# A change to a kernel

A Trainium2 kernel in raw Bass. Each change is traced through the code before it is run; then its result is given, and at the end why.

## The inputs

From the reference program:

~~~python
kernel_name = 'mk_conv_seq_d2_conv_nchw256_r4_ece2c6'
_drawn_inputs = setup_inputs
def setup_inputs(seed: int=0):
    np.random.seed(seed)
    _w = jnp.asarray
    def _rec_inputs():
        import jax
        import jax.numpy as jnp
        _gk = jax.random.key(seed)
        x = -0.000125 + 0.9999 * jax.random.normal(jax.random.fold_in(_gk, 1), (32, 64, 16, 16), jnp.float32)
        return x
    x = _rec_inputs()
    def _L0_conv_setup():
        import jax, jax.numpy as jnp
        from jax import lax
        import numpy as np
        key = jax.random.key(seed)
        k1, k2, k3 = jax.random.split(key, 3)
        B, C, H, W = (32, 64, 16, 16)
        KC, KS = (5, 5)
        x = jax.random.normal(k1, (B, C, H, W), dtype=jnp.float32)
        w_c = jax.random.normal(k2, (1, 1, KC), dtype=jnp.float32) * 0.3
        w_s = jax.random.normal(k3, (1, 2, KS, KS), dtype=jnp.float32) * 0.2
        return {'x': x, 'w_c': w_c, 'w_s': w_s}
    _L0_conv_all = _L0_conv_setup()
    _L0_conv_in = {k: v for k, v in _L0_conv_all.items() if k in ('w_c', 'w_s')}
    del _L0_conv_all
    def _L1_conv_setup():
        import math
        import jax, jax.numpy as jnp
        import numpy as np
        CHANNELS = 64
        NUM_HEADS = 4
        GROUPS = 32
        EPS = 1e-05
        key = jax.random.key(seed)
        ks = jax.random.split(key, 7)
        b, c, h, w = (8, CHANNELS, 48, 48)
        return {'x': jax.random.normal(ks[0], (b, c, h, w), dtype=jnp.float32), 'gn_w': jax.random.uniform(ks[1], (c,), dtype=jnp.float32), 'gn_b': jax.random.normal(ks[2], (c,), dtype=jnp.float32) * 0.02, 'qkv_w': jax.random.normal(ks[3], (3 * c, c), dtype=jnp.float32) * (1.0 / math.sqrt(c)), 'qkv_b': jax.random.normal(ks[4], (3 * c,), dtype=jnp.float32) * 0.02, 'proj_w': jax.random.normal(ks[5], (c, c), dtype=jnp.float32) * (1.0 / math.sqrt(c)), 'proj_b': jax.random.normal(ks[6], (c,), dtype=jnp.float32) * 0.02}
    _L1_conv_all = _L1_conv_setup()
    _L1_conv_in = {k: v for k, v in _L1_conv_all.items() if k in ('gn_w', 'gn_b', 'qkv_w', 'qkv_b', 'proj_w', 'proj_b')}
    del _L1_conv_all
    return {'x': x, 'L0_conv_w_c': _L0_conv_in['w_c'], 'L0_conv_w_s': _L0_conv_in['w_s'], 'L1_conv_gn_w': _L1_conv_in['gn_w'], 'L1_conv_gn_b': _L1_conv_in['gn_b'], 'L1_conv_qkv_w': _L1_conv_in['qkv_w'], 'L1_conv_qkv_b': _L1_conv_in['qkv_b'], 'L1_conv_proj_w': _L1_conv_in['proj_w'], 'L1_conv_proj_b': _L1_conv_in['proj_b']}
def setup_inputs(seed=0):
    import zlib
    import numpy as np
    out = dict(_drawn_inputs(seed))
    spreads = {}
    factors = {'L0_conv_w_c': 6.445,
     'L0_conv_w_s': 15.909,
     'L1_conv_gn_b': 2.963,
     'L1_conv_qkv_b': 3.23,
     'L1_conv_proj_b': 2.797}
    for name, (base, spread) in spreads.items():
        noise = np.random.default_rng([zlib.crc32(name.encode()), seed]).standard_normal(out[name].shape)
        drawn = base * np.exp(spread * noise) if base else spread * noise
        out[name] = jnp.asarray(drawn.astype(out[name].dtype))
    for name, factor in factors.items():
        out[name] = (out[name] * factor).astype(out[name].dtype)
    return out
~~~

## The kernel

This version passes the check below. Lines that stand in the diff are not repeated here, as marked.

~~~python
from contextlib import ExitStack
import concourse.bass as bass
from concourse import mybir
F32 = mybir.dt.float32
BF16 = mybir.dt.bfloat16
ALU = mybir.AluOpType
ACT = mybir.ActivationFunctionType
AX = mybir.AxisListType
P = 128
IMAGES, C, SIDE = 32, 64, 16
N = SIDE * SIDE
PAIRS = IMAGES // 2
HEADS, HD = 4, 16
TILES = N // P
KS = 5
GROUP = 4
GROUPS = PAIRS // GROUP
SLOTS = 6
# ... lines 19 to 24 stand in the diff
KPAD = SIDE * (SIDE + KS - 1)
C_DX, C_BAND = 0, KS * SIDE
C_IDENT = C_BAND + KS * P
C_MEAN = C_IDENT + P
# ... lines 29 to 35 stand in the diff
            return ctx.enter_context(nc.sbuf_tensor(name, shape, dt))
        def sem(name):
            return ctx.enter_context(nc.semaphore(name))
        bank = [ctx.enter_context(nc.psum_tensor(f"bank{i}", [P, 512], F32)) for i in range(8)]
        parts_dram = nc.dram_tensor("parts_dram", [RING, 3, 2, HD, HEADS * 2 * N], BF16).ap()
        gate_dram = nc.dram_tensor("gate_dram", [IMAGES, N], F32).ap()
        xall = sb("xall", [P, PAIRS, N])
        ycall = sb("ycall", [P, PAIRS, N])
        gate = sb("gate", [P, PAIRS, N])
        con = sb("con", [P, C_END])
        wall = sb("wall", [P, 448])
        vec = sb("vec", [P, 5])
        wrow = sb("wrow", [P, KS + 2 * KS * KS])
        ident = con[:, C_IDENT:C_IDENT + P]
        groupavg = con[:, C_GROUP:C_GROUP + P]
        identb = sb("identb", [P, P], BF16)
        ysum = sb("ysum", [P, PAIRS])
        tapprod = sb("tapprod", [P, P * KS])
        band = sb("band", [P, P])
        yscale = sb("yscale", [P, PAIRS])
        bandprod = sb("bandprod", [P, 2 * KS * SIDE * KS])
        bandrow = sb("bandrow", [P, TILES, 2, KS * SIDE])
# ... lines 58 to 64 stand in the diff
        gmv = sb("gmv", [P, 2])
        negvar = sb("negvar", [P, 1])
        vareps = sb("vareps", [P, 1])
        gna = sb("gna", [P, 1])
        gnb = sb("gnb", [P, 1])
        xn = sb("xn", [P, RING, N])
        z32 = sb("z32", [P, 2 * N])
        rest = sb("rest", [P, 2 * N])
        parts = sb("parts", [P, RING, 3, 2 * N], BF16)
        qs = sb("qs", [P, RING, HEADS, 2, N], BF16)
        ks = sb("ks", [P, RING, HEADS, 2, N], BF16)
        negmax = sb("negmax", [P, RING, HEADS, 2, TILES], BF16)
        maxrow = sb("maxrow", [16, RING, P], BF16)
        pt = sb("pt", [P, UNITS, TILES, N])
        vs = sb("vs", [P, RING, TILES, 2, HEADS, 2 * HD])
        rstd = sb("rstd", [P, 1])
        mhalf = sb("mhalf", [P, 1])
        o_tok = sb("otok", [P, 2 * N // 32, 32])
        orec = sb("orec", [P, 2 * N // 32])
        onorm = sb("onorm", [P, 2 * N])
        yo = sb("yo", [P, RING, N])
        b_qk, b_v, b_p, w_gn, b_gn = (vec[:, i:i + 1] for i in range(5))
# ... lines 87 to 92 stand in the diff
        z_bank = bank[5]
        v_psum = bank[6][:, 0:256]
# ... lines 95 to 109 stand in the diff
        gn_stat, gn_var, gn_affine = sem("gn_stat"), sem("gn_var"), sem("gn_affine")
        gs_ready, xn_ready = sem("gs_ready"), sem("xn_ready")
        z_ready, v_ready = sem("z_ready"), sem("v_ready")
        p1_ready, z32_ready = sem("p1_ready"), sem("z32_ready")
        split_step = sem("split_step")
        parts_out, stack_in = sem("parts_out"), [sem(f"stack_in{r}") for r in range(RING)]
        s_ready, max_done = sem("s_ready"), sem("max_done")
        mt_ready, mrow_ready, mrow_in = sem("mt_ready"), sem("mrow_ready"), sem("mrow_in")
        st_ready, exp_done = sem("st_ready"), sem("exp_done")
        vs_ready, pv_done = sem("vs_ready"), sem("pv_done")
        norm_step, y_ready = sem("norm_step"), sem("y_ready")
        rstd_ready = sem("rstd_ready")
        yo_ready, out_ready = sem("yo_ready"), sem("out_ready")
        stored = sem("stored")
        def wait(eng, semaphore, value):
            if not isinstance(value, int) or value > 0:
                eng.wait_ge(semaphore, value)
        def at(t, p):
# ... lines 128 to 136 stand in the diff
            with eng.Fori(0, (LOOP_TO - LOOP_FROM) // RING, 1) as laps:
                for j in range(LOOP_FROM, LOOP_FROM + RING):
                    turn(laps * RING + j, lambda d, j=j: (j + d) % RING, lambda d: True,
                         lambda d, j=j: laps + ((j + d) // RING + 1))
            peeled(range(LOOP_TO, PAIRS + BEHIND))
        block = ctx.enter_context(nc.Block())
        @block.sync
        def _(sp):
            sp.dma_start(wrow[:, :], w_rows.partition_broadcast(P)).then_inc(rows_in, 16)
            sp.dma_start(con[:, 0:C_IDENT], consts[:, 0:C_IDENT]).then_inc(con_in, 16)
            for g in range(GROUPS):
# ... lines 148 to 153 stand in the diff
            for y in range(SIDE // TILES):
                r = slice(SIDE * y, SIDE * (y + 1))
                dst = toep[r, :].rearrange("p (a c) -> p a c", c=TSTRIDE)[:, :, y * SIDE:(y + KS) * SIDE]
# ... lines 157 to 170 stand in the diff
                    sp.dma_start(qs[KQ:KQ + 1, slot(0), :, :, :].rearrange("p h a (t n) -> p (h a t) n", t=TILES),
                                 maxrow[:, slot(0), :]).then_inc(mrow_in, 16)
                if has(2):
                    r = slot(2)
                    wait(sp, parts_out, 16 * (k + 3))
                    for first, q_parts, k_part in ((0, 3, 0), (3, 2, 1), (5, 1, 2)):
                        rows = slice(first * HD, (first + q_parts) * HD)
                        src_q = parts_dram[r, 0:q_parts, 0, :, :].rearrange("s d n -> d s n")
                        src_k = parts_dram[r, k_part, 1, :, :].unsqueeze(1).broadcast_to([HD, q_parts, HEADS * 2 * N])
                        sp.dma_start(qs[rows, r, :, :, :].rearrange("p h a n -> p (h a n)"), src_q).then_inc(stack_in[r], 16)
                        sp.dma_start(ks[rows, r, :, :, :].rearrange("p h a n -> p (h a n)"), src_k).then_inc(stack_in[r], 16)
                if has(3):
                    r = slot(3)
                    wait(sp, split_step, 3 * (k + 4))
                    sp.dma_start(parts_dram[r].rearrange("s g d (h n) -> (g d h) s n", h=HEADS), parts[:, r, :, :]).then_inc(parts_out, 16)
                if has(-2):
                    wait(sp, out_ready, k - 1)
                    if isinstance(k, int):
                        dst = out[2 * (k - 2):2 * (k - 1)].rearrange("i c n -> (i c) n")
# ... lines 190 to 214 stand in the diff
                    wait(pool, split_step, 3 * (k + 3))
                    nc.gpsimd.tensor_tensor(rest[:, :], z32[:, :], parts[:, r, 0, :], ALU.subtract).then_inc(split_step, 1)
                    wait(pool, split_step, 3 * (k + 3) + 1)
# ... lines 218 to 236 stand in the diff
                act.wait_ge(ys_ready, g + 1)
# ... lines 238 to 249 stand in the diff
                        wait(act, st_ready, UNITS * k + u - LEAD + 1)
                        if u == 0:
                            wait(act, pv_done, 2 * (k - 1))
                        if u == LEAD:
                            wait(act, pv_done, 2 * k - 1)
                        nc.scalar.activation(pt[:, (u + LEAD) % UNITS, :, :].rearrange("p t n -> p (t n)"), st_bank[u % 2][:, :],
                                             ACT.Exp, scale=SCALE).then_inc(exp_done, 1)
                    if u == 0 and has(0):
                        wait(act, mt_ready, k + 1)
                        nc.scalar.copy(maxrow[:, slot(0), :], mt_psum).then_inc(mrow_ready, 1)
                    if u == 1 and has(3):
                        wait(act, z_ready, k + 4)
                        wait(act, parts_out, 16 * k)
                        nc.scalar.activation(parts[:, slot(3), 0, :], z_bank[:, :], ACT.Identity, bias=b_qk).then_inc(p1_ready, 1)
                    if u == 2 and has(3):
                        wait(act, split_step, 3 * (k + 2) + 1)
                        nc.scalar.activation(z32[:, :], z_bank[:, :], ACT.Identity, bias=b_qk).then_inc(z32_ready, 1)
                    if u == 5 and has(1):
                        wait(act, v_ready, k + 2)
                        nc.scalar.copy(vs[:, slot(1), :, :, :, :].rearrange("p t a h d -> p (t a h) d")[:, :, 0:HD],
                                       v_psum.rearrange("p (g d) -> p g d", d=HD)).then_inc(vs_ready, 1)
                    if u == 6 and has(-2):
                        wait(act, y_ready, k - 1)
                        if not has(3):
                            wait(act, out_ready, k - 5)
                        nc.scalar.activation(yo[:, slot(-2), :], y_psum, ACT.Identity, bias=pbias[:, 0:1]).then_inc(yo_ready, 1)
# ... lines 276 to 283 stand in the diff
            dve.wait_ge(con_in, 16)
            rows = 2 * KS
            dx_mask = con[:, C_DX:C_DX + SIDE * KS].rearrange("p (x d) -> p x d", d=KS).unsqueeze(1).broadcast_to([P, rows, SIDE, KS])
# ... lines 287 to 309 stand in the diff
                    nc.vector.tensor_reduce(maps[:, :, 1, 2 * p:2 * p + 2],
# ... lines 311 to 316 stand in the diff
            def turn(k, slot, has, lap):
                def gn_stats(i):
                    p = k + 5
                    if i == 0:
                        wait(dve, x1_ready, p + 1)
                        op = nc.vector.bn_stats(bn6[:, :], at(xall, p))
                    elif i == 1:
                        op = nc.vector.bn_aggr(mv[:, :], bn6[:, :])
                    else:
                        wait(dve, gn_stat, 3 * p + 2)
                        op = nc.vector.scalar_tensor_tensor(mv[:, 1:2], mv[:, 0:1], mv[:, 0:1], mv[:, 1:2], ALU.mult, ALU.add)
                    op.then_inc(gn_stat, 1)
                def gn_group(i):
                    p = k + 4
                    if i == 0:
                        wait(dve, gs_ready, p + 1)
                        wait(dve, gn_affine, 2 * p)
                        op = nc.vector.tensor_scalar(gmv[:, :], gs_psum, -1.0, None, ALU.mult)
                    else:
                        wait(dve, gn_var, 3 * p + i)
                        if i == 1:
                            op = nc.vector.scalar_tensor_tensor(negvar[:, :], gmv[:, 0:1], gmv[:, 0:1], gmv[:, 1:2], ALU.mult, ALU.add)
                        else:
                            op = nc.vector.tensor_scalar(vareps[:, :], negvar[:, :], -1.0, EPS, ALU.mult, ALU.add)
                    op.then_inc(gn_var, 1)
                def gn_scale(i):
                    if i == 0:
                        wait(dve, rstd_ready, k + 5)
                        wait(dve, xn_ready, k + 4)
                        nc.vector.tensor_tensor(gna[:, :], rstd[:, :], w_gn, ALU.mult).then_inc(gn_affine, 1)
                    else:
                        wait(dve, gn_affine, 2 * (k + 4) + 1)
                        nc.vector.scalar_tensor_tensor(gnb[:, :], gmv[:, 0:1], gna[:, 0:1], b_gn, ALU.mult, ALU.add).then_inc(gn_affine, 1)
                def norm(i, d):
                    if i == 0:
                        wait(dve, pv_done, 2 * (k + d + 1))
                        op = nc.vector.transpose(o_tok[:, :, :].rearrange("p b c -> p (b c)"), o_bank[:, :])
                    else:
                        wait(dve, norm_step, 4 * (k + d) + i)
                        if i == 1:
                            op = nc.vector.reciprocal(orec[:, :], o_tok[:, :, HD])
                        elif i == 2:
                            op = nc.vector.tensor_tensor(o_tok[:, :, 0:HD], o_tok[:, :, 0:HD],
                                                         orec[:, :].unsqueeze(2).broadcast_to([P, 2 * N // 32, HD]), ALU.mult)
                        else:
                            op = nc.vector.transpose(onorm[:, :], o_tok[:, :, :].rearrange("p b c -> p (b c)"))
                    op.then_inc(norm_step, 1)
                for u in range(UNITS):
                    if u == 5 and has(5):
                        wait(dve, gn_stat, 3 * (k + 5) + 1)
                    if has(1):
                        wait(dve, s_ready, UNITS * (k + 1) + u + 1)
                        nc.vector.tensor_reduce(negmax[:, slot(1), u % HEADS, u // HEADS, :],
                                                s_bank[u % 2][:, :].rearrange("p (t n) -> p t n", t=TILES),
                                                AX.X, ALU.max, negate=True).then_inc(max_done, 1)
                    if u <= 2 and has(4):
# ... lines 373 to 378 stand in the diff
                        if has(4):
                            gn_scale(u - 5)
                        if has(5):
# ... lines 382 to 397 stand in the diff
                        pe.wait_ge(maps_done, 2 * (p - 1))
                    for t in range(TILES):
# ... lines 400 to 421 stand in the diff
                    a, h = u // HEADS, u % HEADS
                    wait(pe, max_done, UNITS * (k + 1) + u - 1)
                    if u == 0:
                        wait(pe, stack_in[slot(1)], lap(1) * 96)
                    for t in range(TILES):
                        mm = pe.matmul(s_bank[u % 2][:, t * N:(t + 1) * N], qs[0:KQ, slot(1), h, a, t * P:(t + 1) * P],
                                       ks[0:KQ, slot(1), h, a, :], start=True, stop=True)
                    mm.then_inc(s_ready, 1)
                def st(u):
                    d, unit = (-1, u + LEAD) if u < LEAD else (0, u - LEAD)
                    a, h = unit // HEADS, unit % HEADS
                    wait(pe, exp_done, UNITS * k + u - LEAD - 1)
                    if unit == 0:
                        wait(pe, mrow_in, 16 * (k + 1))
                    for t in range(TILES):
                        mm = pe.matmul(st_bank[u % 2][:, t * N:(t + 1) * N], ks[0:KQ + 1, slot(d), h, a, t * P:(t + 1) * P],
                                       qs[0:KQ + 1, slot(d), h, a, :], start=True, stop=True)
                    mm.then_inc(st_ready, 1)
                def pv(a, t):
                    if t == 0:
                        wait(pe, exp_done, UNITS * (k - 1) + HEADS * (a + 1))
                        if a == 0:
                            wait(pe, norm_step, 4 * (k - 2) + 1)
                            wait(pe, vs_ready, k)
                    for h in range(HEADS):
                        mm = pe.matmul(o_bank[32 * h:32 * h + 32, a * N:(a + 1) * N], vs[:, slot(-1), t, a, h, :],
                                       pt[:, HEADS * a + h, t, :], start=(t == 0), stop=(t == TILES - 1))
                    if t == TILES - 1:
                        mm.then_inc(pv_done, 1)
                def qk(a):
                    if a == 0:
                        wait(pe, xn_ready, k + 4)
                        wait(pe, z32_ready, k + 3)
                    mm = pe.matmul(z_bank[:, a * N:(a + 1) * N], w_qk[a], xn[:, slot(3), :], start=True, stop=True)
                    if a == 1:
                        mm.then_inc(z_ready, 1)
                def v():
                    wait(pe, mrow_ready, k + 1)
                    for t in range(TILES):
                        mm = pe.matmul(v_psum[:, t * P:(t + 1) * P], xn[:, slot(1), t * P:(t + 1) * P], w_v, start=True, stop=True)
                    mm.then_inc(v_ready, 1)
                def proj():
                    wait(pe, norm_step, 4 * (k - 1))
                    if has(4):
                        wait(pe, gn_var, 3 * (k + 4) + 1)
                    else:
                        wait(pe, yo_ready, k - 2)
                    for a in range(2):
                        mm = pe.matmul(y_psum[64 * a:64 * a + 64, :], w_p, onorm[:, a * N:(a + 1) * N], start=True, stop=True)
                    mm.then_inc(y_ready, 1)
                def groupstats():
                    wait(pe, gn_stat, 3 * (k + 6))
                    wait(pe, gn_var, 3 * (k + 4) + 1)
                    wait(pe, yo_ready, k - 1)
                    mm = pe.matmul(gs_psum, groupavg, mv[:, :], start=True, stop=True)
                    mm.then_inc(gs_ready, 1)
                def maxt():
                    wait(pe, max_done, UNITS * (k + 1))
                    wait(pe, vs_ready, k + 1)
                    mm = pe.transpose(mt_psum, negmax[:, slot(0), :, :, :].rearrange("p h a t -> p (h a t)"), identb[:, :])
                    mm.then_inc(mt_ready, 1)
                for u in range(UNITS):
                    if has(1):
                        s(u)
                    if has(-1 if u < LEAD else 0):
                        st(u)
                    if u == 0 and has(0):
                        maxt()
                    if u in (0, 1) and has(3):
                        qk(u)
                    if u in (2, 3) and has(-1):
                        pv(0, u - 2)
                    if u == 4 and has(1):
                        v()
                    if u == 4 and has(-2):
                        proj()
                    if u in (5, 6) and has(-1):
# ... lines 499 to 505 stand in the diff
    i, j = np.arange(P)[:, None], np.arange(P)[None, :]
    c[:, C_IDENT:C_IDENT + P] = i == j
    band = c[:, C_BAND:C_IDENT].reshape(P, P, KS)
    for d in range(KS):
        band[:, :, d] = (i // C == j // C) & (i - j + KS // 2 == d)
    c[:, C_BAND:C_IDENT] = band.reshape(P, P * KS)
    xp, d = np.arange(SIDE)[:, None], np.arange(KS)[None, :]
    for r in range(P):
# ... lines 514 to 520 stand in the diff
    from concourse.bass_utils import run_bass_kernel_spmd
    x, w_c, w_s, gn_w, gn_b, qkv_w, qkv_b, proj_w, proj_b = (np.asarray(a) for a in (
        x, L0_conv_w_c, L0_conv_w_s, L1_conv_gn_w, L1_conv_gn_b, L1_conv_qkv_w, L1_conv_qkv_b, L1_conv_proj_w, L1_conv_proj_b))
    w_rows = np.concatenate([w_c.reshape(-1), w_s[0, :, ::-1, :].reshape(-1)])
    qk = qkv_w[:2 * C].reshape(2, HEADS, HD, C).transpose(3, 0, 2, 1).reshape(C, 2 * C)
    w_all = np.zeros((P, 448), np.float32)
    w_all[0:C, 0:128] = qk
    w_all[C:P, 128:256] = qk
    w_all[0:C, 256:320] = qkv_w[2 * C:].T
    w_all[C:P, 320:384] = qkv_w[2 * C:].T
    vecs = np.zeros((P, 5), np.float32)
    vecs[:, 0] = qkv_b[:2 * C].reshape(2, HEADS, HD).transpose(0, 2, 1).reshape(-1)
    for h in range(HEADS):
        w_all[32 * h:32 * h + HD, 384:448] = proj_w[:, h * HD:(h + 1) * HD].T
        vecs[32 * h:32 * h + HD, 1] = qkv_b[2 * C + h * HD:2 * C + (h + 1) * HD]
# ... lines 536 to 542 stand in the diff
    program(nc, *args, out)
    r = run_bass_kernel_spmd(nc, [{n: np.ascontiguousarray(a) for n, a in arrays.items()}], core_ids=[0])
    return r.results[0]["out"].reshape(IMAGES, C, SIDE, SIDE)
~~~

## The check

Each version is built for the chip and then run in the instruction-level simulator with its race detector on. The run must end, and the outputs must be finite and agree with the reference within bounds. A version can fail by a data race, a semaphore race, a deadlock, NaN or inf, wrong values, a read of memory that it has not written, or a refusal by the build. The simulator fills memory that was never written with NaN and refuses most reads of bytes that still belong to an earlier tile.

## Change 1, to the kernel above

~~~diff
--- before.py
+++ after.py
@@ -19,6 +19,7 @@
 KQ = SLOTS * HD
 UNITS = 2 * HEADS
 RING = 4
+EARLY = 2
 EPS = 1e-5
 LEAD = HEADS
 SCALE = float(HD) ** -0.5
@@ -29,7 +30,7 @@
 C_GROUP = C_MEAN + 2
 C_END = C_GROUP + P
 TSTRIDE = KPAD + P
-def program(nc, x, w_rows, vecs, w_all, consts, out):
+def program(nc, x, w_rows, vecs, w_all, select, consts, out):
     ctx = ExitStack()
     with ctx:
         def sb(name, shape, dt=F32):
@@ -58,7 +59,9 @@
         toep = sb("toep", [P, 2 * TILES * TSTRIDE])
         junk = sb("junk", [P, 1])
         maps = sb("maps", [P, TILES, 2, IMAGES])
-        gate_s = sb("gate_s", [IMAGES, N])
+        gate_s = sb("gate_s", [2 * GROUP, GROUPS, N])
+        sel = sb("sel", [2 * GROUP, EARLY * P])
+        warm = sb("warm", [P, 512], BF16)
         pbias = sb("pbias", [P, 1])
         bn6 = sb("bn6", [P, 6])
         mv = sb("mv", [P, 2])
@@ -87,6 +90,7 @@
         w_qk = [wall[:, a * P:(a + 1) * P] for a in range(2)]
         w_v = wall[:, 256:384]
         w_p = wall[:, 384:448]
+        gate_bank = bank[3]
         s_bank = [bank[0], bank[1]]
         st_bank = [bank[2], bank[3]]
         o_bank = bank[4]
@@ -95,15 +99,17 @@
         mt_psum = bank[6][0:16, 320:384].bitcast(BF16)
         y_psum = bank[7][:, 0:256]
         gs_psum = bank[7][:, 0:2]
-        rows_in, con_in, ident_in, wall_in, vec_in = sem("rows_in"), sem("con_in"), sem("ident_in"), sem("wall_in"), sem("vec_in")
+        rows_in, con_in, ident_in, wall_in, vec_in, sel_in = sem("rows_in"), sem("con_in"), sem("ident_in"), sem("wall_in"), sem("vec_in"), sem("sel_in")
         x_in = [sem(f"x_in{g}") for g in range(GROUPS)]
         mhalf_ready = sem("mhalf_ready")
         identb_ready, fixed_ready = sem("identb_ready"), sem("fixed_ready")
         ysum_ready, yconv_ready, ys_ready = sem("ysum_ready"), sem("yconv_ready"), sem("ys_ready")
         yc_ready, yt_ready, maps_done = sem("yc_ready"), sem("yt_ready"), sem("maps_done")
+        warm_ready, spread_ready = sem("warm_ready"), sem("spread_ready")
         prod_ready, band_ready, toep_zero, toep_in = sem("prod_ready"), sem("band_ready"), sem("toep_zero"), sem("toep_in")
-        tap_ready, tables_ready = sem("tap_ready"), sem("tables_ready")
-        sconv_ready, gate_ready, gate_out = sem("sconv_ready"), sem("gate_ready"), sem("gate_out")
+        tapprod_ready, tap_ready, tables_ready = sem("tapprod_ready"), sem("tap_ready"), sem("tables_ready")
+        sconv_ready, gate_ready = sem("sconv_ready"), sem("gate_ready")
+        gate_out = [sem(f"gate_out{g}") for g in range(GROUPS)]
         gate_in = [sem(f"gate_in{g}") for g in range(GROUPS)]
         pb_ready, pbias_ready = sem("pb_ready"), sem("pbias_ready")
         u_ready, x1_ready = sem("u_ready"), sem("x1_ready")
@@ -128,9 +134,11 @@
             return t[:, p, :] if isinstance(p, int) else t[:, bass.ds(p, 1), :].rearrange("p a n -> p (a n)")
         AHEAD, BEHIND = 5, 2
         LOOP_FROM, LOOP_TO = 2, 10
-        def pipeline(eng, turn):
+        def pipeline(eng, turn, before):
             def peeled(turns):
                 for k in turns:
+                    if k in before:
+                        before[k]()
                     turn(k, lambda d, k=k: (k + d) % RING, lambda d, k=k: 0 <= k + d < PAIRS,
                          lambda d, k=k: (k + d) // RING + 1)
             peeled(range(-AHEAD, LOOP_FROM))
@@ -148,6 +156,7 @@
                 sp.dma_start(xall[:, g * GROUP:(g + 1) * GROUP, :],
                              x[2 * g * GROUP:2 * (g + 1) * GROUP].rearrange("(g i) c n -> (i c) g n", i=2)).then_inc(x_in[g], 16)
                 if g == 0:
+                    sp.dma_start(sel[:, :], select).then_inc(sel_in, 16)
                     sp.dma_start(con[:, C_IDENT:C_END], consts[:, C_IDENT:C_END]).then_inc(ident_in, 16)
             sp.wait_ge(toep_zero, 1)
             sp.wait_ge(band_ready, 2)
@@ -157,14 +166,24 @@
                 sp.dma_start(dst, bandrow[r, :, :, :].rearrange("p t m n -> p (t m) n")).then_inc(toep_in, 16)
             sp.dma_start(wall[:, :], w_all).then_inc(wall_in, 16)
             sp.dma_start(vec[:, :], vecs).then_inc(vec_in, 16)
-            sp.wait_ge(gate_ready, 1)
-            sp.dma_start(gate_dram, gate_s[:, :]).then_inc(gate_out, 16)
-            sp.wait_ge(gate_out, 16)
-            for g in range(GROUPS):
+            def gate_write(g):
+                sp.wait_ge(gate_ready, g + 1)
+                sp.dma_start(gate_dram[2 * g * GROUP:2 * (g + 1) * GROUP, :], gate_s[:, g, :]).then_inc(gate_out[g], 16)
+            def gate_read(g):
+                sp.wait_ge(gate_out[g], 16)
                 for a in range(2):
                     src = gate_dram[2 * g * GROUP:2 * (g + 1) * GROUP, :].rearrange("(q i) n -> i q n", i=2)[a]
                     sp.dma_start(gate[C * a:C * (a + 1), g * GROUP:(g + 1) * GROUP, :],
                                  src.unsqueeze(0).broadcast_to([C, GROUP, N])).then_inc(gate_in[g], 16)
+            def before_1():
+                gate_read(1)
+                gate_write(2)
+                gate_write(3)
+            def before0():
+                gate_read(2)
+                gate_read(3)
+            gate_write(0)
+            gate_read(0)
             def turn(k, slot, has, lap):
                 if has(0):
                     wait(sp, mrow_ready, k + 1)
@@ -190,25 +209,33 @@
                     else:
                         dst = out[bass.ds(2 * (k - 2), 2)].rearrange("i c n -> (i c) n")
                     sp.dma_start(dst, at(xall, k - 2)).then_inc(stored, 16)
-            pipeline(sp, turn)
+            pipeline(sp, turn, {-2: lambda: gate_write(1), -1: before_1, 0: before0})
             sp.wait_ge(stored, 16 * PAIRS)
         @block.gpsimd
         def _(pool):
             nc.gpsimd.memset(mhalf[:, :], -0.5).then_inc(mhalf_ready, 1)
+            nc.gpsimd.memset(warm[:, :], 0.0).then_inc(warm_ready, 1)
             nc.gpsimd.memset(toep[:, :], 0.0).then_inc(toep_zero, 1)
             pool.wait_ge(mhalf_ready, 1)
+            pool.wait_ge(rows_in, 16)
+            pool.wait_ge(con_in, 16)
+            nc.gpsimd.tensor_tensor(tapprod[:, :].rearrange("p (c d) -> p c d", d=KS),
+                                    con[:, C_BAND:C_IDENT].rearrange("p (c d) -> p c d", d=KS),
+                                    wrow[:, 0:KS].unsqueeze(1).broadcast_to([P, P, KS]), ALU.mult).then_inc(tapprod_ready, 1)
             nc.gpsimd.memset(vs[:, :, :, :, :, :].rearrange("p r t a h d -> p (r t a h) d")[:, :, HD:2 * HD], 1.0).then_inc(fixed_ready, 1)
             pool.wait_ge(fixed_ready, 1)
             nc.gpsimd.memset(ks[KQ:KQ + 1, :, :, :, :], 1.0).then_inc(fixed_ready, 1)
             pool.wait_ge(fixed_ready, 2)
             def turn(k, slot, has, lap):
-                if has(5):
+                if has(5) and not (isinstance(k, int) and k + 5 < EARLY):
+                    pool.wait_ge(x1_ready, EARLY)
                     for g in [(k + 5) // GROUP] if isinstance(k, int) else range(1, GROUPS):
                         pool.wait_ge(gate_in[g], 32)
                     nc.gpsimd.tensor_tensor(at(ycall, k + 5), at(ycall, k + 5), at(gate, k + 5), ALU.mult).then_inc(u_ready, 1)
                     pool.wait_ge(u_ready, k + 6)
                     nc.gpsimd.tensor_tensor(at(xall, k + 5), at(ycall, k + 5), at(xall, k + 5), ALU.add).then_inc(x1_ready, 1)
-                if has(3):
+                on_pool = has(3) and not (isinstance(k, int) and k + 3 == 0)
+                if on_pool:
                     r = slot(3)
                     wait(pool, p1_ready, k + 4)
                     wait(pool, z32_ready, k + 4)
@@ -218,19 +245,19 @@
                 if has(4):
                     wait(pool, gn_var, 3 * (k + 5))
                     nc.gpsimd.tensor_tensor(rstd[:, :], vareps[:, :], mhalf[:, :], ALU.pow).then_inc(rstd_ready, 1)
-                if has(3):
+                if on_pool:
                     nc.gpsimd.tensor_scalar(parts[:, r, 1, :], rest[:, :], 1.0, 0.0, ALU.mult, ALU.add).then_inc(split_step, 1)
                     wait(pool, split_step, 3 * (k + 3) + 2)
                     nc.gpsimd.tensor_tensor(parts[:, r, 2, :], rest[:, :], parts[:, r, 1, :], ALU.subtract).then_inc(split_step, 1)
                 if has(-2):
                     wait(pool, yo_ready, k - 1)
                     nc.gpsimd.tensor_tensor(at(xall, k - 2), yo[:, slot(-2), :], at(xall, k - 2), ALU.add).then_inc(out_ready, 1)
-            pipeline(pool, turn)
+            pipeline(pool, turn, {})
         @block.scalar
         def _(act):
             act.wait_ge(mhalf_ready, 1)
             nc.scalar.activation(junk[:, :], mhalf[:, :], ACT.Sigmoid).then_inc(tables_ready, 1)
-            for g in range(GROUPS):
+            def channel_gate(g):
                 act.wait_ge(yconv_ready, g + 1)
                 nc.scalar.activation(yscale[:, g * GROUP:(g + 1) * GROUP], bank[2][:, g * GROUP:(g + 1) * GROUP],
                                      ACT.Copy, scale=1.0 / N).then_inc(ys_ready, 1)
@@ -238,12 +265,22 @@
                 for p in range(g * GROUP, (g + 1) * GROUP):
                     nc.scalar.activation(ycall[:, p, :], xall[:, p, :], ACT.Sigmoid,
                                          scale=yscale[:, p:p + 1]).then_inc(yc_ready, 1)
+            def spatial_gate(g):
+                act.wait_ge(sconv_ready, g + 1)
+                nc.scalar.activation(gate_s[:, g, :], bank[4][0:2 * GROUP, 0:N], ACT.Sigmoid).then_inc(gate_ready, 1)
+            channel_gate(0)
+            channel_gate(1)
+            spatial_gate(0)
+            channel_gate(2)
+            channel_gate(3)
             act.wait_ge(ident_in, 16)
             nc.scalar.copy(identb[:, :], ident).then_inc(identb_ready, 1)
-            act.wait_ge(sconv_ready, 1)
-            nc.scalar.activation(gate_s[:, :], bank[4][0:IMAGES, 0:N], ACT.Sigmoid).then_inc(gate_ready, 1)
-            act.wait_ge(tables_ready, 1)
-            nc.scalar.activation(junk[:, :], mhalf[:, :], ACT.Exp).then_inc(tables_ready, 1)
+            act.wait_ge(pbias_ready, 1)
+            def before_2():
+                for g in range(1, GROUPS):
+                    spatial_gate(g)
+                act.wait_ge(tables_ready, 1)
+                nc.scalar.activation(junk[:, :], mhalf[:, :], ACT.Exp).then_inc(tables_ready, 1)
             def turn(k, slot, has, lap):
                 for u in range(UNITS):
                     if has(-1 if u < LEAD else 0):
@@ -276,8 +313,7 @@
                     if u == 7 and has(4):
                         wait(act, gn_affine, 2 * (k + 5))
                         nc.scalar.activation(xn[:, slot(4), :], at(xall, k + 4), ACT.Identity, bias=gnb[:, 0:1], scale=gna[:, 0:1]).then_inc(xn_ready, 1)
-            act.wait_ge(pbias_ready, 1)
-            pipeline(act, turn)
+            pipeline(act, turn, {-2: before_2})
         @block.vector
         def _(dve):
             dve.wait_ge(rows_in, 16)
@@ -287,23 +323,18 @@
             dx_w = wrow[:, KS:KS + rows * KS].rearrange("p (r d) -> p r d", d=KS).unsqueeze(2).broadcast_to([P, rows, SIDE, KS])
             nc.vector.tensor_tensor(bandprod[:, :].rearrange("p (r x d) -> p r x d", r=rows, d=KS), dx_mask, dx_w,
                                     ALU.mult).then_inc(prod_ready, 1)
-            nc.vector.tensor_tensor(tapprod[:, :].rearrange("p (c d) -> p c d", d=KS),
-                                    con[:, C_BAND:C_IDENT].rearrange("p (c d) -> p c d", d=KS),
-                                    wrow[:, 0:KS].unsqueeze(1).broadcast_to([P, P, KS]), ALU.mult).then_inc(prod_ready, 1)
             dve.wait_ge(prod_ready, 1)
-            for t in range(TILES):
-                nc.vector.tensor_reduce(bandrow[:, t, :, :].rearrange("p m n -> p (m n)"),
-                                        bandprod[:, :].rearrange("p (n d) -> p n d", d=KS), AX.X, ALU.add).then_inc(band_ready, 1)
-            dve.wait_ge(prod_ready, 2)
+            nc.vector.tensor_reduce(bandrow[:, 0, :, :].rearrange("p m n -> p (m n)"),
+                                    bandprod[:, :].rearrange("p (n d) -> p n d", d=KS), AX.X, ALU.add).then_inc(band_ready, 1)
+            dve.wait_ge(band_ready, 1)
+            nc.vector.tensor_copy(bandrow[:, 1, :, :], bandrow[:, 0, :, :]).then_inc(band_ready, 1)
+            dve.wait_ge(tapprod_ready, 1)
             nc.vector.tensor_reduce(band[:, :], tapprod[:, :].rearrange("p (c d) -> p c d", d=KS), AX.X, ALU.add).then_inc(tap_ready, 1)
             def ysums(g):
                 dve.wait_ge(x_in[g], 16)
                 nc.vector.tensor_reduce(ysum[:, g * GROUP:(g + 1) * GROUP], xall[:, g * GROUP:(g + 1) * GROUP, :],
                                         AX.X, ALU.add).then_inc(ysum_ready, 1)
-            ysums(0)
-            for g in range(GROUPS):
-                if g + 1 < GROUPS:
-                    ysums(g + 1)
+            def channel_maps(g):
                 for p in range(g * GROUP, (g + 1) * GROUP):
                     dve.wait_ge(yt_ready, p + 1)
                     product = bank[p % 2][:, 0:2 * (P + 2)].rearrange("p (t n) -> p t n", t=TILES)
@@ -311,6 +342,21 @@
                                             product[:, :, 0:P].rearrange("p t (i c) -> p t i c", c=C),
                                             AX.X, ALU.max).then_inc(maps_done, 1)
                     nc.vector.tensor_copy(maps[:, :, 0, 2 * p:2 * p + 2], product[:, :, P:P + 2]).then_inc(maps_done, 1)
+            def early_x1(p):
+                dve.wait_ge(spread_ready, p + 1)
+                nc.vector.tensor_tensor(ycall[:, p, :], ycall[:, p, :], gate_bank[:, p * N:(p + 1) * N], ALU.mult).then_inc(u_ready, 1)
+                dve.wait_ge(u_ready, p + 1)
+                nc.vector.tensor_tensor(xall[:, p, :], ycall[:, p, :], xall[:, p, :], ALU.add).then_inc(x1_ready, 1)
+            def before_3():
+                channel_maps(1)
+            def before_2():
+                channel_maps(2)
+                channel_maps(3)
+            ysums(0)
+            ysums(1)
+            channel_maps(0)
+            ysums(2)
+            ysums(3)
             dve.wait_ge(pb_ready, 1)
             dve.wait_ge(vec_in, 16)
             nc.vector.tensor_tensor(pbias[:, :], bank[5][:, 0:1], b_p, ALU.add).then_inc(pbias_ready, 1)
@@ -373,6 +419,14 @@
                         gn_group(u)
                     if u <= 2 and has(-2):
                         norm(u + 1, -2)
+                    if u == 2 and isinstance(k, int) and k + 3 == 0:
+                        dve.wait_ge(p1_ready, 1)
+                        dve.wait_ge(z32_ready, 1)
+                        nc.vector.tensor_tensor(rest[:, :], z32[:, :], parts[:, 0, 0, :], ALU.subtract).then_inc(split_step, 1)
+                        dve.wait_ge(split_step, 1)
+                        nc.vector.tensor_copy(parts[:, 0, 1, :], rest[:, :]).then_inc(split_step, 1)
+                        dve.wait_ge(split_step, 2)
+                        nc.vector.tensor_tensor(parts[:, 0, 2, :], rest[:, :], parts[:, 0, 1, :], ALU.subtract).then_inc(split_step, 1)
                     if u == 3 and has(5):
                         gn_stats(0)
                     if u in (5, 6):
@@ -382,16 +436,17 @@
                             gn_stats(u - 4)
                     if u == 7 and has(-1):
                         norm(0, -1)
-            pipeline(dve, turn)
+            pipeline(dve, turn, {-5: lambda: early_x1(0), -4: lambda: early_x1(1), -3: before_3, -2: before_2})
         @block.tensor
         def _(pe):
-            pe.wait_ge(tap_ready, 1)
-            for g in range(GROUPS):
+            pe.wait_ge(warm_ready, 1)
+            for _ in range(16):
+                pe.matmul(bank[6][:, :], warm[:, 0:P], warm[:, :], start=True, stop=True)
+            def channel_conv(g):
                 pe.wait_ge(ysum_ready, g + 1)
                 pe.matmul(bank[2][:, g * GROUP:(g + 1) * GROUP], band[:, :], ysum[:, g * GROUP:(g + 1) * GROUP],
                           start=True, stop=True).then_inc(yconv_ready, 1)
-                if g == 0:
-                    pe.wait_ge(ident_in, 16)
+            def transposes(g):
                 for p in range(g * GROUP, (g + 1) * GROUP):
                     pe.wait_ge(yc_ready, p + 1)
                     if p >= 2:
@@ -400,22 +455,43 @@
                         mm = pe.matmul(bank[p % 2][:, t * (P + 2):(t + 1) * (P + 2)], ycall[:, p, t * P:(t + 1) * P],
                                        con[:, C_IDENT:C_GROUP], start=True, stop=True)
                     mm.then_inc(yt_ready, 1)
+            def spatial_conv(g):
+                pe.wait_ge(maps_done, 2 * (g + 1) * GROUP)
+                if g:
+                    pe.wait_ge(gate_ready, g)
+                for t in range(TILES):
+                    for m in range(2):
+                        c = (2 * t + m) * TSTRIDE - t * P + KS // 2 * SIDE
+                        mm = pe.matmul(bank[4][0:2 * GROUP, 0:N], maps[:, t, m, 2 * g * GROUP:2 * (g + 1) * GROUP], toep[:, c:c + N],
+                                       start=(t == 0 and m == 0), stop=(t == TILES - 1 and m == 1))
+                mm.then_inc(sconv_ready, 1)
+            def before_2():
+                spatial_conv(1)
+                transposes(2)
+                transposes(3)
+                spatial_conv(2)
+                spatial_conv(3)
+            pe.wait_ge(tap_ready, 1)
+            channel_conv(0)
+            pe.wait_ge(ident_in, 16)
+            transposes(0)
+            channel_conv(1)
             pe.wait_ge(wall_in, 16)
             pe.wait_ge(vec_in, 16)
             for a in range(2):
                 mm = pe.matmul(bank[5][64 * a:64 * a + 64, 0:1], w_p, b_v, start=True, stop=True)
             mm.then_inc(pb_ready, 1)
-            pe.wait_ge(maps_done, 2 * PAIRS)
             pe.wait_ge(toep_in, 16 * SIDE // TILES)
-            for t in range(TILES):
-                for m in range(2):
-                    c = (2 * t + m) * TSTRIDE - t * P + KS // 2 * SIDE
-                    mm = pe.matmul(bank[4][0:IMAGES, 0:N], maps[:, t, m, :], toep[:, c:c + N],
-                                   start=(t == 0 and m == 0), stop=(t == TILES - 1 and m == 1))
-            mm.then_inc(sconv_ready, 1)
+            spatial_conv(0)
+            channel_conv(2)
+            channel_conv(3)
+            pe.wait_ge(gate_ready, 1)
+            pe.wait_ge(sel_in, 16)
+            for p in range(EARLY):
+                pe.matmul(gate_bank[:, p * N:(p + 1) * N], sel[:, p * P:(p + 1) * P], gate_s[:, 0, :],
+                          start=True, stop=True).then_inc(spread_ready, 1)
             pe.wait_ge(identb_ready, 1)
             pe.wait_ge(fixed_ready, 2)
-            pe.wait_ge(gate_ready, 1)
             pe.wait_ge(pbias_ready, 1)
             def turn(k, slot, has, lap):
                 def s(u):
@@ -499,7 +575,7 @@
                         pv(1, u - 5)
                     if u == 7 and has(5):
                         groupstats()
-            pipeline(pe, turn)
+            pipeline(pe, turn, {-4: lambda: transposes(1), -2: before_2})
 def constants():
     import numpy as np
     c = np.zeros((P, C_END), np.float32)
@@ -514,7 +590,8 @@
         c[r, C_DX:C_DX + SIDE * KS] = (r % SIDE - xp + KS // 2 == d).reshape(-1)
     c[:, C_GROUP:C_GROUP + P] = 0.5 * (i // 2 == j // 2)
     c[:, C_MEAN:C_MEAN + 2] = (i // C == np.arange(2)[None, :]) / C
-    return c
+    sel = (np.arange(2 * GROUP)[:, None] == np.arange(EARLY * P)[None, :] // C).astype(np.float32)
+    return c, sel
 def kernel(x, L0_conv_w_c, L0_conv_w_s, L1_conv_gn_w, L1_conv_gn_b, L1_conv_qkv_w, L1_conv_qkv_b, L1_conv_proj_w, L1_conv_proj_b):
     import numpy as np
     import concourse.bacc as bacc
@@ -536,7 +613,8 @@
     for i, v in ((2, proj_b), (3, gn_w), (4, gn_b)):
         vecs[0:C, i] = v
         vecs[C:P, i] = v
-    arrays = {"x": x.reshape(IMAGES, C, N), "w_rows": w_rows, "vecs": vecs, "w_all": w_all, "consts": constants()}
+    con, sel = constants()
+    arrays = {"x": x.reshape(IMAGES, C, N), "w_rows": w_rows, "vecs": vecs, "w_all": w_all, "select": sel, "consts": con}
     nc = bacc.Bacc("TRN2", target_bir_lowering=False, num_devices=1)
     args = [nc.dram_tensor(n, list(a.shape), F32, kind="ExternalInput").ap() for n, a in arrays.items()]
     out = nc.dram_tensor("out", [IMAGES, C, N], F32, kind="ExternalOutput").ap()
~~~

### Trace

1. Hunks in order.
 - `EARLY = 2`, the `select` input, `sel` [8, 256], `warm` [128, 512] BF16, and `gate_s` reshaped to [8, 4, 256].
 - `gate_bank = bank[3]`; new `sel_in`, `warm_ready`, `spread_ready`, `tapprod_ready`; `gate_out` becomes one semaphore per group.
 - `pipeline` takes hooks (`before`).
 - SP: gate writes and reads go per group.
 - Pool: `tapprod` moves here, x1 is skipped for pairs 0 and 1, and the split is skipped for pair 0.
 - ACT: `channel_gate` and `spatial_gate` are interleaved.
 - DVE: the band copy, `channel_maps` hooks, `early_x1`, and pair 0's split.
 - PE: warm-up into `bank[6]`, `channel_conv`, `transposes` and `spatial_conv` reordered, and a spread matmul into `bank[3]`.
 - Host: the selector matrix.

2. Space and shapes. `gate_s` grows from 1 KiB to 4 KiB per partition, `sel` takes 1 KiB and `warm` 1 KiB. Growth is 5 KiB. The big buffers are `xall`, `ycall`, `gate`, `qs`, `ks` and `pt` at 16 KiB each, `parts` 12 KiB, `vs` 8 KiB and `toep` 7 KiB. With the rest, the sum is near 155 KiB, far below about 208 KiB.

3. Selector values. `sel[r, c]` is 1 where `r == c // 64`. For p=0, columns 0..127 select image 0 for partitions 0–63 and image 1 for 64–127. For p=1 they select images 2 and 3. This equals the DMA layout of `gate`, and `sel_in` and `gate_ready` 1 stand before the read.

4. `tapprod` on Pool: `pool.wait_ge(rows_in, 16)` and `pool.wait_ge(con_in, 16)` precede it. All operands are SBUF. DVE waits `tapprod_ready` 1 before reducing. The copy of `bandrow` waits `band_ready` 1, and SP still waits for 2. These values agree.

5. Is `split_step` raised by two engines at once? DVE raises 1, 2, 3 in turn -3, each after the previous one. Pool's first use is turn -2, where `wait(pool, split_step, 3 * (k + 3))` is 3. ACT's rewrite of `z32` at k=-2 waits for 1, which is DVE's subtract. Pool's writes to `rest` follow value 3, so the owners hand over in order.

6. `u_ready` and `x1_ready`: DVE raises them for pairs 0 and 1. Pool starts at k=-3 with `pool.wait_ge(x1_ready, EARLY)`, so its first increments make 3. DVE's waits for `u_ready` 1 and 2 cannot be met by Pool.

7. Could the hooks lock?
 - PE `transposes(1)` for p=6 needs `maps_done` 10, made in DVE `before_3`.
 - DVE reaches that after turns -5 and -4, which need `gs_ready` 1 (PE turn -5, earlier than `transposes(1)`) and `rstd_ready` 1 (Pool turn -4).
 - In turn -3 DVE waits `p1_ready` 1. ACT gives it after `z_ready` 1, from PE turn -3, which needs `xn_ready` 1 from ACT turn -4.
 - PE `before_2` then needs `maps_done` 16 (already made), then 24 and 32 from DVE `before_2`, and `gate_ready` 1 to 3 from ACT `before_2`.
 - SP's `gate_write(1)` precedes turn -2, and Pool needs `gate_in[1]` only at k=-1 (p=4). `before0` supplies groups 2 and 3, first needed at k=2 at the earliest wait.
 No cycle appears.

8. `ycall` and `xall`: does `early_x1(0)` overwrite what PE transposes read? The spread stands after `transposes(0)` on PE, and matmuls complete in program order by the Trainium skill (TensorE page). `spread_ready` therefore also covers those reads and ACT's sigmoid of pair 0.

9. `bank[4]`: `spatial_conv(g)` waits `gate_ready` g, so ACT's read of the previous group is finished. `bank[0]` and `bank[1]`: `maps_done` 2(p-1) covers the pair two back, and `spatial_conv(3)` waits for all 32 before `s` takes these banks. `bank[6]` warm-up has no reader.

10. `bank[2]`: formerly `transposes(g)`, with `pe.wait_ge(yc_ready, p + 1)`, separated one channel matmul from the next, which implied that ACT's `yscale` read was over. Now PE runs `channel_conv(2)` then `channel_conv(3)`, and the second waits only `ysum_ready` 4. ACT reads columns 8..11 after `yconv_ready` 3 while PE may write columns 12..15. Likewise `channel_conv(2)` follows `channel_conv(1)` with waits on `wall_in`, `vec_in`, `maps_done` 8, `toep_in` and `ysum_ready` 3. None of these comes from ACT's group 1 read: `maps_done` 8 covers pairs 0..3 only. Bytes are disjoint, the bank and quadrants are shared, and nothing orders the pair.

11. `bank[3]`: the spread loop writes `gate_bank[:, p * N:(p + 1) * N]`, each [128, 256] fp32, both halves of one 2 KiB bank, and each raises `spread_ready` by 1. DVE's `early_x1(0)` has `dve.wait_ge(spread_ready, p + 1)`, value 1. It then reads columns 0..255 on all 128 partitions. PE's next instruction is the p=1 matmul into columns 256..511, with no wait in between. Is DVE late enough to miss it? Before this it only needs `pb_ready`, `vec_in` and its own pbias add; `pb_ready` comes before the spatial convolution on PE. So DVE normally waits at `spread_ready` 1 and starts while the second matmul streams. No line orders the two.

12. Does disjointness excuse it? The Trainium skill (PSUM page) states that TensorE writing and VectorE reading one bank and quadrant at the same time collide even with disjoint columns, and that guarding goes by bank and quadrant, not address. Both accesses cover all four quadrants. The products would be right under a byte-only view, so this is a bank conflict rather than an overlap of bytes.

13. Later use of `bank[3]` by `st` at k=0 follows DVE's reads through the `xn_ready` chain. The later `s`, `st`, `z` and `o` banks keep their waits.

14. Weighing: the values, the semaphores' ownership and the progress of the hooks all hold. Two PSUM hazards remain: step 11, overlapping on the ordinary schedule since the second matmul directly follows the first, and step 10, possible according to when `ysum_ready` arrives. Step 10's instructions come earlier, but step 11 is the more certain. Both are one kind of failure. The forecast is a data race through a PSUM bank conflict; the doubt is whether disjoint columns of a bank count against this version.

Verdict before the run: it fails with a data race (chance of passing: 36 in 100).

### Result

The version failed with a data race.

~~~text
PsumBankConflict: PSUM bank conflict (core 0): PE WRITE(bank2) and the earlier Activation READ(bank2) both use PSUM bank 2, partitions 0-31, and nothing orders them: the earlier instruction is Activation instruction #7 and engine PE is only synchronized with Activation instructions through #6.
Prior Instruction I-682 : ACT Activation wait:S[yconv_ready]>=2 out=[dt.float32@yscale_set+4:[[16, 128], [1, 4]]] in=[dt.float32@bank2_set+4:[[512, 128], [1, 4]], 0, 0.00390625, 0] func=ActivationFunctionType.Copy  update:S[ys_ready]++1
Current Instruction I-2102 :  PE Matmult wait:S[ysum_ready]>=3 out=[dt.float32@bank2_set+8:[[512, 128], [1, 4]]] in=[dt.float32@ysum_set+8:[[16, 128], [1, 4]], dt.float32@band_set:[[128, 128], [1, 128]]] start_tensor_calc=True stop_tensor_calc=True tile_size=(128, 128) tile_position=(0, 0)  update:S[yconv_ready]++1
~~~

## Trying a fix

Step 10 already found the reported fault. Matmul I-2102, `channel_conv(2)`, waits only `ysum_ready` 3, while ACT read I-682 (`yconv_ready` 2, columns 4 to 7, raising `ys_ready`) may still use bank 2. Step 11's same slip in bank 3 needs mending too.

~~~diff
--- before.py
+++ after.py
@@ -344,5 +344,5 @@
                     nc.vector.tensor_copy(maps[:, :, 0, 2 * p:2 * p + 2], product[:, :, P:P + 2]).then_inc(maps_done, 1)
             def early_x1(p):
-                dve.wait_ge(spread_ready, p + 1)
+                dve.wait_ge(spread_ready, 1)
                 nc.vector.tensor_tensor(ycall[:, p, :], ycall[:, p, :], gate_bank[:, p * N:(p + 1) * N], ALU.mult).then_inc(u_ready, 1)
                 dve.wait_ge(u_ready, p + 1)
@@ -445,4 +445,6 @@
             def channel_conv(g):
                 pe.wait_ge(ysum_ready, g + 1)
+                if g:
+                    pe.wait_ge(ys_ready, g)
                 pe.matmul(bank[2][:, g * GROUP:(g + 1) * GROUP], band[:, :], ysum[:, g * GROUP:(g + 1) * GROUP],
                           start=True, stop=True).then_inc(yconv_ready, 1)
@@ -489,6 +491,7 @@
             pe.wait_ge(sel_in, 16)
             for p in range(EARLY):
-                pe.matmul(gate_bank[:, p * N:(p + 1) * N], sel[:, p * P:(p + 1) * P], gate_s[:, 0, :],
-                          start=True, stop=True).then_inc(spread_ready, 1)
+                mm = pe.matmul(gate_bank[:, p * N:(p + 1) * N], sel[:, p * P:(p + 1) * P], gate_s[:, 0, :],
+                               start=True, stop=True)
+            mm.then_inc(spread_ready, 1)
             pe.wait_ge(identb_ready, 1)
             pe.wait_ge(fixed_ready, 2)
~~~

`ys_ready` g marks ACT's read of group g-1 complete before PE writes bank 2 again. For bank 3, the only `spread_ready` increment now follows both matmuls, so neither write can meet DVE's reads. No cycle arises: ACT needs `sconv_ready` 1 before its group 2 read, and PE supplies it before `channel_conv(2)`. No space is added. A fault hidden behind the first report, perhaps around the hooks or left-out lines, remains the main risk. Chance of passing: 86 in 100.

The patched version passed the check.

The passing run confirms both bank orders only as a pair; the bank 3 hunk was not tested alone, and the patched version was not run on a chip. The patch cures the fault. For `channel_conv(1)` the new wait adds nothing, since `transposes(0)` already covers group 0's copy. DVE's pair 0 work gives up its overlap with pair 1's spread matmul, while the early path, the warm-up and the hooks stay. The printed lines show no further place to mend.

## Why change 1 failed

The deciding rule goes by bank and quadrant, not bytes, and it comes from the Trainium skill (PSUM page). The page measured TensorE writes against ScalarE reads at disjoint columns raising `PSUM_COLLISION` with wrong reads. A chip is harmed if the two overlap in time.

Before the change, `transposes(g)` stood between successive channel matmuls. Its `yc_ready` waits covered sigmoids that ACT issues only after `act.wait_ge(ys_ready, g + 1)`, so the copy had finished its read.

The trace in hindsight. The forecast was right. Step 10 names the exact pair, so it decided the case. Step 14 ranked another first, "step 11 the more certain"; but PE issues `channel_conv(2)` before the spread matmuls, and the checker objected to the missing order there.

Step 7: "`gate_ready` 1 to 3 from ACT `before_2`" is false. Value 1 comes from `spatial_gate(0)` before the pipeline; the hook gives 2 to 4. Step 11: "it only needs" omits `ysums` and `channel_maps(0)`; PE's own waits on `ysum_ready` 4 and `maps_done` 8 cover those. Step 2: the printed sizes sum to about 160 KiB after the change, not "near 155 KiB"; the margin still holds.

The result settles that disjoint columns count. Step 11's hazard follows from the same rule, though no run reported it; the patched version raises `spread_ready` once, after both matmuls, so it is gone.

To carry over. When work between two accesses to one PSUM bank is moved away, list which waits in it proved that another engine's access had finished, and judge by bank and quadrant even where the columns are disjoint.
